# A change to a kernel

A Trainium2 kernel in raw Bass. Each change is traced through the code before it is run; then its result is given, and at the end why.

## The inputs

From the reference program:

~~~python
kernel_name = 'mk_adaln_attn_ffn_d1_seqx_r8_5ad9c4'
~~~

The reference program's inputs, by name, type and shape:

~~~text
x: float32 [128, 32, 256]
cond_2048: float32 [128, 256]
L0_cond_rms_weight: float32 [256]
L0_cond_Wk: float32 [256, 256]
L0_cond_Wo: float32 [256, 256]
L0_cond_ln_gamma: float32 [256]
L0_cond_ln_beta: float32 [256]
L0_attn_W_attn: float32 [256, 768]
L0_attn_b_attn: float32 [768]
L0_attn_W_proj: float32 [256, 256]
L0_attn_b_proj: float32 [256]
L0_cond2_W_ih: float32 [256, 768]
L0_cond2_W_hh: float32 [256, 768]
L0_cond2_b_ih: float32 [768]
L0_cond2_b_hh: float32 [768]
L0_ffn_weight: float32 [256, 256]
L0_ffn_scale_weight: float32 [256]
L0_ffn_bias: float32 [256]
~~~

## The kernel

This version passes the check below. Parts that the changes do not touch are left out, as marked.

~~~python
from contextlib import ExitStack
import numpy as np
import concourse.bass as bass
from concourse import mybir
ALU = mybir.AluOpType
ACT = mybir.ActivationFunctionType
AX_X = mybir.AxisListType.X
F32 = mybir.dt.float32
I32 = mybir.dt.int32
F32R = mybir.dt.float32r
B, S, E = 128, 32, 256
NH, HD = 32, 8
NBLK = 8
P = 128
C = E // P
TB = P // S
GT = 4
GB = GT * TB
NG = B // GB
NT = B // TB
# ... lines 21 to 25 left out
GC = GT * P
GH = 2
TH = GT // GH
# ... lines 29 to 42 left out
def shape_constants():
# ... lines 44 to 46 left out
    fill = np.tile(np.where(causal, 0.0, MASKED - (k - q) * slope), (TB, 1))
    keep = np.tile(causal.astype(np.float32), (TB, 1))
    key = np.tile(np.exp((np.arange(S) - (S - 1)) * slope), P // S)[:, None]
    member = np.zeros((P, MH), np.float32)
    share = np.zeros((P, GC), np.float32)
# ... lines 52 to 58 left out
NCONST = K_SHARE + GC
def adaln_attn_gru_ffn(nc, x_tok, x_feat, cond_t, wkwo, wqkv, wp, wih, whh, wf, vecs, rows, consts, v_dram, out):
    ctx = ExitStack()
    with ctx:
        def sb(name, shape, dt=F32):
            return ctx.enter_context(nc.sbuf_tensor(name, shape, dt))
        def sem(name):
            return ctx.enter_context(nc.semaphore(name))
        xf = sb("xf", [P, C, NG, S, GB])
        yT_r = [sb(f"yT_r{k}", [P, C, GC], F32R) for k in range(2)]
# ... lines 69 to 75 stand in the diff
        blk_pair = sb("blk_pair", [P, C, NBLK, 2, GB])
        ssq = sb("ssq", [P, 1])
        dotq = sb("dotq", [P, 1])
        rinv = sb("rinv", [P, 1])
        cs = sb("cs", [P, 1])
        cT = sb("cT", [1, P])
        cmx = sb("cmx", [1, GB])
        csum = sb("csum", [1, GB])
        ra = sb("ra", [P, MH])
        share_r = sb("share_r", [P, GC], F32R)
        proj_r = sb("proj_r", [P, E], F32R)
        st = sb("st", [P, GT, 6])
        mv = sb("mv", [P, GT, 2])
        rstd = sb("rstd", [P, GT])
        centre = sb("centre", [P, GT])
        minus_half = sb("minus_half", [P, GT])
        minus_one = sb("minus_one", [P, GT])
        carrier = sb("carrier", [P, 3])
# ... lines 94 to 100 stand in the diff
        brz = sb("brz", [P, 4])
        row = sb("row", [P, NROW, E])
        bq = sb("bq", [P, C])
        b_out = sb("b_out", [P, C])
# ... lines 105 to 112 stand in the diff
            kbd = attention_only.enter_context(nc.sbuf_tensor("kbd", [P, C, KH, GC], F32))
            vbd = attention_only.enter_context(nc.sbuf_tensor("vbd", [P, HG + 1, GH, TB, TH * VW], F32))
            qn = attention_only.enter_context(nc.sbuf_tensor("qn", [P, 2, C, GC], F32))
            kn = attention_only.enter_context(nc.sbuf_tensor("kn", [P, C, GC], F32))
# ... lines 117 to 124 stand in the diff
        zg = sb("zg", [P, C, B])
        zc = sb("zc", [P, C, B])
        zh = sb("zh", [P, C, B])
        npre = sb("npre", [P, C, B])
        ng = sb("ng", [P, C, B])
        ost = sb("ost", [P, 2, C, 4 * B])
        x_r = [sb(f"x_r{k}", [P, C, S * B], F32R) for k in range(2)]
        h_r = [sb(f"h_r{k}", [P, 2, C, 4 * B], F32R) for k in range(2)]
        ident = kst[:, K_ID:K_ID + P]
        keep = kst[:, K_KEEP:K_KEEP + S].bitcast(I32)
# ... lines 135 to 137 left out
        ps_s = ctx.enter_context(nc.psum_tensor("ps_s", [P, 1024], F32))
        ps_t = ctx.enter_context(nc.psum_tensor("ps_t", [P, 1024], F32))
        ps_o = ctx.enter_context(nc.psum_tensor("ps_o", [P, 512], F32))
        ps_m = ctx.enter_context(nc.psum_tensor("ps_m", [P, 512], F32))
        ps_a = ctx.enter_context(nc.psum_tensor("ps_a", [P, 1024], F32))
# ... lines 143 to 149 left out
        warm_zeros = sem("warm_zeros")
# ... lines 151 to 191 left out
        bv_mm = sem("bv_mm")
# ... lines 193 to 199 left out
        k_in = [sem("k_in0"), sem("k_in1")]
        v_in = [sem("v_in0"), sem("v_in1")]
        sc_mm = sem("sc_mm")
        sc_out = sem("sc_out")
        sc_max = sem("sc_max")
        sc_sub = [sem("sc_sub_dve"), sem("sc_sub_pool")]
        sc_exp = sem("sc_exp")
        pt_mm = sem("pt_mm")
        pt_out = sem("pt_out")
        pv_mm = sem("pv_mm")
# ... lines 210 to 216 stand in the diff
        g_r = sem("g_r")
        g_z = sem("g_z")
        g_n = sem("g_n")
        n_filled = sem("n_filled")
        s_r = sem("s_r")
        s_z = sem("s_z")
        zc_done = sem("zc_done")
        zh_done = sem("zh_done")
        rh_done = sem("rh_done")
        npre_done = sem("npre_done")
        n_done = sem("n_done")
        nz_done = sem("nz_done")
        h_done = sem("h_done")
        w_hi = sem("w_hi")
        w_lo = sem("w_lo")
        x_hi = sem("x_hi")
        x_lo = sem("x_lo")
        h_hi = sem("h_hi")
        h_lo = sem("h_lo")
        f_mm = sem("f_mm")
        f_out = sem("f_out")
# ... lines 238 to 243 stand in the diff
            return {"r": ps_s, "z": ps_t, "n": ps_a}[which][:, m * 512:(m + 1) * 512]
        def slot_of(which, m, t):
            return (t - FILL_OFFSET[which, m]) % 4
        def gate_part(which, m, t):
            slot = slot_of(which, m, t)
            return gate_bank(which, m)[:, slot * B:(slot + 1) * B]
        def x_pair(x, c, u):
            return x[:, c, 2 * u * B:(2 * u + 2) * B]
        def step_pair(c, u):
            return xf[:, c, :, 2 * u:2 * u + 2, :].rearrange("p g t b -> p t g b")
# ... lines 254 to 259 left out
        def _(sp):
            sp.dma_start(xf[:, :, 0, :, :].rearrange("p c t b -> p c (t b)"), x_feat[0]).then_inc(l_xf0[0], DMA)
# ... lines 262 to 265 left out
            sp.dma_start(xg[:, :, :], x_group(0)).then_inc(l_xg, DMA)
            sp.dma_start(w_qkv[:, :, :], wqkv).then_inc(l_attn, DMA)
            sp.dma_start(xf[:, :, 1, :, :].rearrange("p c t b -> p c (t b)"), x_feat[1]).then_inc(l_xf0[1], DMA)
            sp.dma_start(w_p[:, :, :], wp).then_inc(l_attn, DMA)
            sp.dma_start(xf[:, :, 2, :, :].rearrange("p c t b -> p c (t b)"), x_feat[2]).then_inc(l_xf0[2], DMA)
            for dst, src in ((w_ih, wih), (w_hh, whh), (w_f, wf)):
# ... lines 272 to 278 left out
            def save_v(k, half):
                sp.dma_start(v_dram[bass.ds(k, 1), half, :, :, :].rearrange("o h p n -> p (o h) n"),
                             vn[:, half, :, :]).then_inc(v_saved, DMA)
            def load_v(k, half):
                for h in range(HG):
                    sp.dma_start(vbd[32 * h:32 * h + 32, h, half, :, :],
                                 v_dram[bass.ds(k, 1), half, h, :, :].rearrange("o (b s) n -> s (o b) n", b=TB)
                                 ).then_inc(v_in[half], DMA)
            sp.wait_ge(z_done, 2)
            sp.dma_start(xg[:, :, :], x_group(1)).then_inc(l_xg, DMA)
# ... lines 289 to 297 left out
            def group_loads(g, norm_ahead, cond_ahead):
                if cond_ahead:
                    sp.wait_ge(blk_sum, C * g + 3 * C)
                    sp.dma_start(xf[:, :, bass.ds(g + 3, 1), :, :].rearrange("p c o t b -> p c (o t b)"),
                                 x_feat[bass.ds(g + 3, 1), :, :, :].rearrange("o p c n -> (o p) c n")
                                 ).then_inc(l_xf, DMA)
                if norm_ahead:
                    sp.wait_ge(z_done, 2 * g + 4)
                    sp.dma_start(xg[:, :, :], x_group(g + 2)).then_inc(l_xg, DMA)
# ... lines 307 to 321 left out
            for g in range(NG - 3):
                group_loads(g, True, True)
            group_loads(NG - 3, True, False)
            group_loads(NG - 2, False, False)
# ... lines 326 to 328 left out
            def store_last(half):
                f = QUADS - 1
                cols = slice(2 * half * B, (2 * half + 2) * B)
                sp.wait_ge(f_out, 4 * C * f + 4 * half + 4)
                sp.dma_start(out[f, :, :, cols], ost[:, f % 2, :, cols]).then_inc(stored[f % 2][half], DMA)
            for f in range(QUADS - 1):
                for m in range(C):
                    store(f, m)
            store_last(0)
            store_last(1)
            for q in range(2):
                for m in range(C):
# ... lines 341 to 347 stand in the diff
            nc.gpsimd.memset(proj_r[:, :].bitcast(F32), 0.0).then_inc(proj_zero, 1)
            nc.gpsimd.memset(kbd[:, :, :, :], 0.0).then_inc(zeroed, 1)
            pool.wait_ge(pool_consts, 3)
            def inverse_std(k):
                pool.wait_ge(bn_done, 2 * k + 2)
                pool.wait_ge(y_done, GT * k)
                nc.gpsimd.tensor_tensor(rstd[:, :], mv[:, :, 1], eps_t[:, :], ALU.add).then_inc(eps_added, 1)
                nc.gpsimd.tensor_tensor(centre[:, :], mv[:, :, 0], minus_one[:, :], ALU.mult).then_inc(mean_neg, 1)
                pool.wait_ge(eps_added, k + 1)
                nc.gpsimd.tensor_tensor(rstd[:, :], rstd[:, :], minus_half[:, :], ALU.pow).then_inc(std_done, 1)
# ... lines 358 to 363 left out
            def rest_of_y(k):
                for c in range(C):
                    pool.wait_ge(yt_hi, C * k + c + 1)
                    pool.wait_ge(yt_out, C * k + c + 1)
                    nc.gpsimd.tensor_tensor(yT_r[1][:, c, :], yT[:, c, :], yT_r[0][:, c, :],
                                            ALU.subtract).then_inc(yt_lo, 1)
            def block_sums(k):
                pool.wait_ge(l_xf, DMA * (k - 2))
                pool.wait_ge(kw_mm, k)
                for c in range(C):
                    four = xf[:, c, k, :, :].rearrange("p (n a w) b -> p n a w b", a=2, w=2)
                    nc.gpsimd.tensor_tensor(blk_pair[:, c, :, :, :], four[:, :, :, 0, :], four[:, :, :, 1, :],
                                            ALU.add).then_inc(blk_half, 1)
                for c in range(C):
                    pool.wait_ge(blk_half, C * (k - 3) + c + 1)
                    nc.gpsimd.tensor_tensor(blkT[:, c, :, :].rearrange("p b n -> p n b"), blk_pair[:, c, :, 0, :],
                                            blk_pair[:, c, :, 1, :], ALU.add).then_inc(blk_sum, 1)
# ... lines 381 to 386 left out
            def softmax_shift(n):
                _, kept, shifted, m = halves(n % 2)[1]
                pool.wait_ge(sc_max, 2 * n + 2)
                nc.gpsimd.tensor_tensor(shifted, kept, m.unsqueeze(2).to_broadcast([P, NH // 2, S]),
                                        ALU.subtract).then_inc(sc_sub[1], 1)
            softmax_shift(0)
            for g in range(NG):
                for i in range(GT):
                    n = GT * g + i
                    if i == 0 and g + 1 < NG:
                        rest_of_y(g + 1)
                    if i == 0 and g + 2 < NG:
                        inverse_rms(g + 2)
                    if n + 1 < NT:
                        softmax_shift(n + 1)
                    if i == 1 and g + 3 < NG:
                        block_sums(g + 3)
                    if i == 2 and g + 2 < NG:
                        inverse_std(g + 2)
        @block.scalar
        def _(act):
            def copy_out(dst, src):
                return nc.scalar.activation(dst, src, ACT.Copy)
            def cond_out(k, bank, first=False):
# ... lines 411 to 414 left out
                copy_out(kw_sb[:, :, :].rearrange("p a e -> p (a e)"), bank).then_inc(kw_out, 1)
            def round_proj(k, first=False):
# ... lines 417 to 421 left out
                copy_out(proj_r[0:MH, :], proj_ps).then_inc(proj_hi, 1)
# ... lines 423 to 425 left out
            def normalise_tokens(k, tiles=range(GT)):
# ... lines 427 to 438 left out
            def q_chunk(k, m):
                act.wait_ge(q_mm, C * k + m + 1)
                if m == 0 and k >= 2:
                    act.wait_ge(sc_mm, 2 * GT * (k - 1))
                nc.scalar.activation(qn[:, k % 2, m, :], ps_a[:, m * GC:(m + 1) * GC], ACT.Identity,
                                     bias=bq[:, m:m + 1], scale=SCALE).then_inc(q_out, 1)
            def k_chunk(k, m):
                act.wait_ge(k_mm, C * k + m + 1)
                if m == 0 and k >= 1:
                    for half in range(GH):
# ... lines 449 to 458 left out
            def softmax_exp(n, p):
                for h in range(2):
                    act.wait_ge(sc_sub[h], n + 1)
                    part = sc[:, p, h * 512:(h + 1) * 512]
                    nc.scalar.activation(part, part, ACT.Exp).then_inc(sc_exp, 1)
            def probs_out(n):
                for h in range(2):
                    act.wait_ge(pt_mm, 2 * n + h + 1)
                    act.wait_ge(pv_mm, n)
                    copy_out(pT[:, h * HW:(h + 1) * HW, :].rearrange("p q n -> p (q n)"),
# ... lines 469 to 475 stand in the diff
            cond_exp(0)
            round_proj(0, first=True)
            act.wait_ge(l_attn, 2 * DMA)
# ... lines 479 to 484 stand in the diff
            transpose_out(0)
            act.wait_ge(w_ready, 1)
            q_chunk(0, 0)
            q_chunk(0, 1)
            cond_exp(1)
            k_chunk(0, 0)
            k_chunk(0, 1)
            v_half(0, 0)
            v_half(0, 1)
            round_proj(1)
# ... lines 495 to 497 left out
            def tile_step(g, i):
                n = GT * g + i
                last_group = g + 1 == NG
                if i == 0 and not last_group:
                    transpose_out(g + 1)
                if i == 1 and g + 2 < NG:
# ... lines 504 to 513 left out
                if i == 1 and g + 2 < NG:
                    round_proj(g + 2)
                if i == 2 and not last_group:
                    v_half(g + 1, 0)
                    v_half(g + 1, 1)
                if i == 3 and g + 2 < NG:
                    normalise_tokens(g + 2)
                if n + 1 < NT:
                    softmax_exp(n + 1, (n + 1) % 2)
                if i == 3 and g + 3 < NG:
                    cond_out(g + 3, ps_a[:, 0:512])
# ... lines 525 to 530 stand in the diff
                    else:
                        copy_out(w_f_r[0][:, :, :], w_f[:, :, :]).then_inc(w_hi, 1)
            for g in range(NG):
                for i in range(GT):
                    tile_step(g, i)
            attn_out(NT - 1)
            def gates(t):
                for gate, dst, mm, done, b0 in (("r", rg, g_r, s_r, 0), ("z", zg, g_z, s_z, 2)):
                    act.wait_ge(mm, t + 1)
                    for c in range(C):
                        nc.scalar.activation(dst[:, c, :], gate_part(gate, c, t), ACT.Sigmoid,
                                             bias=brz[:, b0 + c:b0 + c + 1]).then_inc(done, 1)
                for c in range(C):
                    act.wait_ge(npre_done, C * t + c + 1)
                    nc.scalar.activation(ng[:, c, :], npre[:, c, :], ACT.Tanh).then_inc(n_done, 1)
            def round_state(t):
                f, slot = t // 4, t % 4
                if slot == 0 and f >= 2:
                    act.wait_ge(f_mm, 2 * f - 2)
                act.wait_ge(h_done, C * t + C)
                copy_out(h_r[0][:, f % 2, :, slot * B:(slot + 1) * B], hT[:, t % 2, :, :]).then_inc(h_hi, 1)
            def round_input(u):
# ... lines 553 to 559 stand in the diff
            for t in range(S):
                gates(t)
                round_state(t)
                if t % 2 == 0 and t + 6 < S:
                    round_input(t // 2 + 3)
        @block.vector
        def _(dve):
            def block_sums(k, loaded, n, first=False):
                dve.wait_ge(loaded, n)
                if not first:
                    dve.wait_ge(kw_mm, k)
                for c in range(C):
                    src = xf[:, c, bass.ds(k, 1), :, :].rearrange("p o (n w) b -> p (o n) b w", w=S // NBLK)
                    nc.vector.tensor_reduce(blkT[:, c, :, :].rearrange("p b n -> p n b"), src,
                                            axis=AX_X, op=ALU.add).then_inc(blk_sum, 1)
# ... lines 575 to 578 left out
            def cond_sums(k):
                dve.wait_ge(kw_out, k + 1)
                keys = kw_sb[:, 0, :]
                nc.vector.tensor_tensor_reduce(out=junk[:, 0, :], in0=keys, in1=keys, scale=1.0, scalar=0.0,
                                               op0=ALU.mult, op1=ALU.add, accum_out=ssq[:, :]).then_inc(kw_red, 1)
                nc.vector.tensor_tensor_reduce(out=junk[:, 1, :], in0=keys, in1=wqr[:, :], scale=1.0, scalar=0.0,
                                               op0=ALU.mult, op1=ALU.add, accum_out=dotq[:, :]).then_inc(kw_red, 1)
                dve.wait_ge(kw_red, 2 * k + 2)
                nc.vector.tensor_scalar(rinv[:, :], ssq[:, :], 1.0 / E, EPS, ALU.mult, ALU.add).then_inc(c_mean, 1)
# ... lines 588 to 592 left out
            def cond_shift(k):
# ... lines 594 to 596 left out
                nc.vector.tensor_tensor(cTv, row_ps, cmx[:, :].unsqueeze(2).to_broadcast([1, GB, NBLK]),
                                        ALU.subtract).then_inc(c_sub, 1)
            def cond_normalise(k):
                dve.wait_ge(c_exp, k + 1)
                nc.vector.tensor_reduce(csum[:, :], cTv, axis=AX_X, op=ALU.add).then_inc(c_sum, 1)
# ... lines 602 to 610 left out
            def rest_of_proj(k):
                dve.wait_ge(proj_hi, k + 1)
                nc.vector.tensor_tensor(proj_r[LO_ROW:MH, :], proj_ps[LO_ROW:MH, :], proj_r[LO_ROW:MH, :],
                                        ALU.subtract).then_inc(proj_lo, 1)
            def add_proj(k):
                dve.wait_ge(l_xg, DMA * (k + 1))
                for h in range(2):
# ... lines 618 to 620 left out
                    nc.vector.tensor_tensor(y[:, 2 * h:2 * h + 2, :].rearrange("p t e -> p (t e)"),
                                            xg[:, 2 * h:2 * h + 2, :].rearrange("p t e -> p (t e)"),
                                            ps_a[:, h * 512:(h + 1) * 512], ALU.add).then_inc(z_done, 1)
            def token_stats(k):
                for i in range(GT):
                    dve.wait_ge(z_done, 2 * k + i // 2 + 1)
                    last = nc.vector.bn_stats(st[:, i, :], y[:, i, :])
                last.then_inc(bn_done, 1)
            def mean_and_variance(k):
                dve.wait_ge(bn_done, 2 * k + 1)
                nc.vector.memset(carrier[:, 2:3], 0.0)
                for i in range(GT):
                    last = nc.vector.bn_aggr(mv[:, i, :], st[:, i, :])
                last.then_inc(bn_done, 1)
            def rest_of_weights(m):
                cols = slice(m * E, (m + 1) * E)
                dve.wait_ge(wqkv_hi, m + 1)
                nc.vector.tensor_tensor(w_qkv_r[1][:, :, cols], w_qkv[:, :, cols], w_qkv_r[0][:, :, cols],
                                        ALU.subtract).then_inc(wqkv_lo, 1)
# ... lines 640 to 652 left out
            def softmax_shift(n, p):
                _, kept, shifted, m = halves(p)[0]
                dve.wait_ge(sc_max, 2 * n + 1)
                nc.vector.tensor_tensor(shifted, kept, m.unsqueeze(2).to_broadcast([P, NH // 2, S]),
                                        ALU.subtract).then_inc(sc_sub[0], 1)
            def normalise(n):
                dve.wait_ge(pv_mm, n + 1)
                o5 = ps_o[:, 0:NQ * 40].rearrange("p (q s d) -> p q s d", q=NQ, s=HG + 1)
                nc.vector.reciprocal(rden[:, :].rearrange("p (q s) -> p q s", s=HG),
                                     o5[:, :, HG, 0:HG]).then_inc(den_inv, 1)
                dve.wait_ge(den_inv, n + 1)
                nc.vector.tensor_tensor(
# ... lines 665 to 677 stand in the diff
                1).to_broadcast([P, NH, S])).then_inc(filled, 1)
            cond_scores(0)
            cond_shift(0)
            cond_normalise(0)
            select_blocks(0)
            nc.vector.memset(ones, 0.0).then_inc(filled, 1)
            rest_of_proj(0)
            rest_of_weights(0)
            block_sums(1, l_xf0[1], DMA)
            add_proj(0)
            token_stats(0)
            mean_and_variance(0)
# ... lines 690 to 695 stand in the diff
                last = nc.vector.tensor_copy(slot, key_factor[32 * h:32 * h + 32, :].unsqueeze(1).to_broadcast(
                    [32, GT * TB * NQ, 1]))
            last.then_inc(zeroed, 1)
            cond_sums(1)
            cond_scores(1)
            cond_shift(1)
            cond_normalise(1)
            dve.wait_ge(bv_mm, 1)
            nc.vector.tensor_tensor(b_out[:, :], ps_s[:, 0:C], vec[:, V_BPROJ:V_BPROJ + C],
                                    ALU.add).then_inc(b_out_done, 1)
# ... lines 706 to 715 left out
            nc.vector.tensor_tensor(w_f[:, :, :], w_f[:, :, :],
                                    row[:, R_FSC, :].unsqueeze(1).to_broadcast([P, C, E]), ALU.mult).then_inc(w_ready, 1)
            nc.vector.tensor_tensor(brz[:, :], vec[:, V_BIH:V_BIH + 4], vec[:, V_BHH:V_BHH + 4],
                                    ALU.add).then_inc(w_ready, 1)
            def rest_of_gru_weights(i):
                w, w_r = (w_ih[:, i, :], [r[:, i, :] for r in w_ih_r]) if i < C else (
                    w_f[:, :, :], [r[:, :, :] for r in w_f_r])
                dve.wait_ge(w_hi, i + 1)
                nc.vector.tensor_tensor(w_r[1], w, w_r[0], ALU.subtract).then_inc(w_lo, 1)
            def tile_step(g, i):
                n = GT * g + i
                norm_ahead = g + 2 < NG
                if n > 0:
                    normalise(n - 1)
                if norm_ahead and i == 1:
                    cond_shift(g + 2)
                if norm_ahead and i == 2:
# ... lines 733 to 738 stand in the diff
                    cond_normalise(g + 2)
                if norm_ahead and i == 2:
                    token_stats(g + 2)
                if n + 1 < NT:
                    softmax_max(n + 1, (n + 1) % 2)
                if norm_ahead and i == 1:
                    select_blocks(g + 2)
                if n + 1 < NT:
                    softmax_shift(n + 1, (n + 1) % 2)
                if norm_ahead and i == 2:
                    mean_and_variance(g + 2)
                if norm_ahead and i == 0:
# ... lines 751 to 765 stand in the diff
                if t == 0:
                    dve.wait_ge(n_filled, C)
                for c in range(C):
                    dve.wait_ge(s_r, C * t + c + 1)
                    nc.vector.scalar_tensor_tensor(rg[:, c, :], ps_o[:, c * B:(c + 1) * B],
                                                   vec[:, V_BHH + 4 + c:V_BHH + 5 + c], rg[:, c, :],
                                                   ALU.add, ALU.mult).then_inc(rh_done, 1)
                for c in range(C):
                    dve.wait_ge(rh_done, C * t + c + 1)
                    nc.vector.scalar_tensor_tensor(npre[:, c, :], gate_part("n", c, t),
                                                   vec[:, V_BIH + 4 + c:V_BIH + 5 + c], rg[:, c, :],
                                                   ALU.add, ALU.add).then_inc(npre_done, 1)
                dve.wait_ge(s_z, C * t + C)
                nc.vector.tensor_scalar(zc[:, :, :], zg[:, :, :], -1.0, 1.0, ALU.mult, ALU.add).then_inc(zc_done, 1)
# ... lines 780 to 785 left out
                for c in range(C):
                    dve.wait_ge(nz_done, C * t + c + 1)
                    nc.vector.tensor_tensor(new[:, c, :], ng[:, c, :], zh[:, c, :], ALU.add).then_inc(h_done, 1)
            def rest_of_state(t):
                f, part = t // 4, slice(t % 4 * B, (t % 4 + 1) * B)
                dve.wait_ge(h_hi, t + 1)
                nc.vector.tensor_tensor(h_r[1][:, f % 2, :, part], hT[:, t % 2, :, :], h_r[0][:, f % 2, :, part],
                                        ALU.subtract).then_inc(h_lo, 1)
            def rest_of_input(u):
                for c in range(C):
                    dve.wait_ge(x_hi, C * u + c + 1)
                    lo, hi = (x_pair(x, c, u).rearrange("p (t g b) -> p t g b", t=2, g=NG)
                              for x in (x_r[1], x_r[0]))
                    nc.vector.tensor_tensor(lo, step_pair(c, u), hi, ALU.subtract).then_inc(x_lo, 1)
            def emit_step(f, m, e, src):
                nc.vector.scalar_tensor_tensor(
                    ost[:, f % 2, m, e * B:(e + 1) * B].rearrange("p (g b) -> p g b", g=NG),
                    src.rearrange("p (g b) -> p g b", g=NG),
                    vec[:, V_FFNB + m:V_FFNB + m + 1], xf[:, m, :, 4 * f + e, :],
                    ALU.add, ALU.add).then_inc(f_out, 1)
            def emit(f, m):
                if f >= 2:
                    dve.wait_ge(stored[f % 2][m], DMA * (f // 2))
                dve.wait_ge(f_mm, C * f + m + 1)
                for e in range(4):
                    emit_step(f, m, e, ps_m[:, e * B:(e + 1) * B])
            def emit_last(half, bank):
                f = QUADS - 1
                dve.wait_ge(f_mm, C * f + half + 1)
                if half == 0:
                    for m in range(C):
                        dve.wait_ge(stored[f % 2][m], DMA * (f // 2))
# ... lines 818 to 824 stand in the diff
                state(t)
                rest_of_state(t)
                f = t // 4 - 1
                if f >= 0 and t % 4 == 1:
                    emit(f, 0)
                if f >= 0 and t % 4 == 2:
                    emit(f, 1)
                if t % 2 == 0 and t + 6 < S:
                    rest_of_input(t // 2 + 3)
            emit_last(0, ps_m)
            emit_last(1, gate_bank("r", 0))
        @block.tensor
        def _(pe):
            def block_product(k, bank, c):
                pe.wait_ge(blk_sum, C * k + C)
                last = nc.tensor.matmul(bank, blkT[:, c, :, :].rearrange("p b n -> p (b n)"), w_kwo[:, c, :],
                                        start=(c == 0), stop=(c == C - 1))
                if c == C - 1:
                    last.then_inc(kw_mm, 1)
# ... lines 844 to 856 left out
            def spread_proj(k):
                pe.wait_ge(proj_lo, k + 1)
                for i in range(GT):
                    last = nc.tensor.matmul(ps_a[:, i * E:(i + 1) * E], share_r[:, i * P:(i + 1) * P],
                                            proj_r[:, :], start=True, stop=True)
                    if i % 2:
                        last.then_inc(r_mm, 1)
            def transpose_y(k, sums_ahead=True):
# ... lines 865 to 867 left out
                for c in range(C):
                    for i in range(GT):
                        pe.wait_ge(y_done, GT * k + i + 1)
                        last = nc.tensor.transpose(ps_a[:, c * 512 + i * P:c * 512 + (i + 1) * P],
                                                   y[:, i, c * P:(c + 1) * P], ident)
                    last.then_inc(yt_mm, 1)
            def project_qk(k, first_col, done, m):
                bank = ps_a[:, m * GC:(m + 1) * GC]
                for a, b in ((0, 0), (1, 0), (0, 1)):
                    if b == 1:
                        pe.wait_ge(yt_lo, C * k + C)
                    for c in range(C):
                        last = nc.tensor.matmul(bank, w_qkv_r[a][:, c, first_col + m * P:first_col + (m + 1) * P],
                                                yT_r[b][:, c, :], start=(a == b == c == 0), stop=(b == 1 and c == C - 1))
                last.then_inc(done, 1)
            def project_v(k, h):
                for i in (2 * h, 2 * h + 1):
                    for c in range(C):
                        for a, b in ((0, 0), (1, 0), (0, 1)):
                            last = nc.tensor.matmul(ps_a[:, i * E:(i + 1) * E], yT_r[a][:, c, i * P:(i + 1) * P],
                                                    w_qkv_r[b][:, c, 2 * E:3 * E], start=(a == b == c == 0),
                                                    stop=(b == 1 and c == C - 1))
                last.then_inc(v_mm, 1)
            def value_bias():
                for m in range(C):
                    for c in range(C):
                        last = nc.tensor.matmul(ps_s[:, m:m + 1], w_p[:, c, m * P:(m + 1) * P],
                                                vec[:, V_BV + c:V_BV + c + 1], start=(c == 0), stop=(c == C - 1))
                last.then_inc(bv_mm, 1)
            def work_ahead(k, i, h):
# ... lines 898 to 901 left out
                elif i == 1:
                    pe.wait_ge(q_out, 2 * k + h + 1)
                    project_qk(k, E, k_mm, h)
                elif i == 2:
                    pe.wait_ge(k_out, 2 * k + h + 1)
                    if 0 < k < NG - 1:
                        pe.wait_ge(z_done, 2 * k + 2 + h + 1)
                    project_v(k, h)
            def scores(n, g, i, first=False):
# ... lines 911 to 914 left out
                for c in range(C):
                    for r in range(RH):
                        rows = slice(r * P // RH, (r + 1) * P // RH)
                        for b in range(TB):
                            cols = slice(i * P + b * S, i * P + (b + 1) * S)
                            out_cols = slice((r * C + c) * KH * S, (r * C + c + 1) * KH * S)
                            last = nc.tensor.matmul(ps_s[b * S:(b + 1) * S, out_cols], qn[rows, g % 2, c, cols],
                                                    kbd[rows, c, :, cols], start=True, stop=True,
                                                    tile_position=(r * P // RH, b * S))
                        if c == C - 1:
                            last.then_inc(sc_mm, 1)
            def transpose_probs(n, p, first=False):
                for h in range(2):
# ... lines 928 to 930 left out
                    for q in range(HW):
                        col = (h * HW + q) * P
                        last = nc.tensor.transpose(ps_t[:, col:col + P], sc[:, p, col:col + P], ident)
                    last.then_inc(pt_mm, 1)
            def probs_v(n, g, i):
                pe.wait_ge(v_in[i // 2], HG * DMA * (g + 1))
                pe.wait_ge(pt_out, 2 * n + 2)
                for q in range(NQ):
                    for b in range(TB):
                        col = i % TH * VW + q * HD
                        last = nc.tensor.matmul(
                            ps_o[32 * b:32 * b + 32, q * 40:(q + 1) * 40], pT[:, q, 32 * b:32 * b + 32],
                            vbd[:, :, i // TH, b, col:col + HD],
                            start=True, stop=True, tile_position=(0, 32 * b))
                last.then_inc(pv_mm, 1)
            def transpose_attn(n):
                pe.wait_ge(o_norm, n + 1)
# ... lines 948 to 964 stand in the diff
            block_products(0, ps_a[:, 0:512])
            keep_warm(5)
            pe.wait_ge(l_small, 3 * DMA)
            cond_row(0)
            keep_warm(4)
            cond_col(0)
            batch_proj(0)
            pe.wait_ge(share_ready, 1)
            spread_proj(0)
            block_products(1, ps_m[:, :])
# ... lines 975 to 991 left out
            scores(0, 0, 0, first=True)
            pe.wait_ge(z_done, 4)
            block_products(2, ps_a[:, 0:512])
            def tile_step(g, i):
                n = GT * g + i
                last_group, norm_ahead = g + 1 == NG, g + 2 < NG
                if i == 0 and not last_group:
                    transpose_y(g + 1, norm_ahead)
                if n + 1 < NT:
                    scores(n + 1, (n + 1) // GT, (n + 1) % GT)
# ... lines 1002 to 1009 stand in the diff
                    work_ahead(g + 1, i, 0)
                    work_ahead(g + 1, i, 1)
                if norm_ahead and i == 0:
                    cond_row(g + 2)
                if g + 3 < NG and i == 3:
                    pe.wait_ge(v_out, 2 * g + 4)
                    block_products(g + 3, ps_a[:, 0:512])
# ... lines 1017 to 1022 stand in the diff
                    spread_proj(g + 2)
            for g in range(NG):
# ... lines 1025 to 1031 stand in the diff
                        last = nc.tensor.matmul(dst, w_r[a][:, c, col:col + P], rhs_r[b][:, c, :],
                                                start=first, stop=(c == C - 1 and a == 1), skip_group_check=True)
                        first = False
                return last
            GATE_COL = {"r": 0, "z": E, "n": 2 * E}
            def from_input(gate, m, t, read):
                last = t
                while last + 1 < S and slot_of(gate, m, last + 1) != 0:
                    last += 1
                slots = slice(slot_of(gate, m, t) * B, (slot_of(gate, m, last) + 1) * B)
                pe.wait_ge(x_lo, C * (last // 2 + 1))
                if read is not None:
                    pe.wait_ge(*read)
                return exact_product(gate_bank(gate, m)[:, slots], w_ih_r, GATE_COL[gate] + m * P,
                                     [x[:, :, t * B:(last + 1) * B] for x in x_r])
            def from_state(t, gates):
                old = hT[:, (t + 1) % 2, :, :]
                for which in gates:
                    done = {"r": g_r, None: g_n, "z": g_z}[which]
                    col = {"r": 0, "z": E, None: 2 * E}[which]
                    for c in range(C):
                        for m in range(C):
                            dst = gate_part(which, m, t) if which else ps_o[:, m * B:(m + 1) * B]
                            last = nc.tensor.matmul(dst, w_hh[:, c, col + m * P:col + (m + 1) * P], old[:, c, :],
                                                    start=(which is None and c == 0 and m == 0), stop=(c == C - 1),
                                                    skip_group_check=True)
                    last.then_inc(done, 1)
            def ffn(f, m):
# ... lines 1060 to 1062 left out
                exact_product(ps_m[:, :], w_f_r, m * P, [h[:, f % 2, :, :] for h in h_r]).then_inc(f_mm, 1)
            def ffn_last(half, bank):
                f = QUADS - 1
                cols = slice(2 * half * B, (2 * half + 2) * B)
                pe.wait_ge(h_lo, 4 * f + 2 * half + 2)
                for m in range(C):
                    last = exact_product(bank[:, 2 * m * B:(2 * m + 2) * B], w_f_r, m * P,
                                         [h[:, f % 2, :, cols] for h in h_r], first=(m == 0))
                last.then_inc(f_mm, 1)
            def refill(t):
# ... lines 1073 to 1075 left out
                    from_input("z", 0, t + 1, (s_z, C * t + 1))
                if t % 4 == 0:
                    from_input("r", 1, t + 1, (s_r, C * t + 2))
                    from_input("z", 1, t + 1, (s_z, C * t + 2))
                if t % 4 == 1:
                    if f >= 0:
                        ffn(f, 0)
                    from_input("n", 0, t + 1, (npre_done, C * t + 1))
                if t % 4 == 2:
                    if f >= 0:
                        ffn(f, 1)
# ... lines 1087 to 1093 stand in the diff
            from_state(0, ("r",))
            for m in range(C):
                from_input("n", m, 0, None).then_inc(n_filled, 1)
            for m in (1, 0):
                from_input("z", m, 0, None)
            from_state(0, ("z",))
            refill(0)
            for t in range(1, S):
                pe.wait_ge(h_done, C * t)
                from_state(t, ("r", None, "z"))
                refill(t)
                if t == S - 1:
                    pe.wait_ge(f_out, 4 * C * (QUADS - 1))
                    ffn_last(0, ps_m)
            ffn_last(1, gate_bank("r", 0))
def kernel(x, cond_2048, L0_cond_rms_weight, L0_cond_Wk, L0_cond_Wo, L0_cond_ln_gamma, L0_cond_ln_beta,
# ... lines 1110 to 1118 left out
    def qk_cols(w):
        return w.reshape(-1, RH, C, KH, HD).transpose(0, 2, 1, 4, 3).reshape(-1, E)
    def v_cols(w):
        return w.reshape(-1, NQ, HG, HD).transpose(0, 2, 1, 3).reshape(-1, E)
    def feature(v):
        return v.reshape(-1, P).T
    vecs = np.concatenate([feature(a[n]) for n in (
        "L0_cond_ln_gamma", "L0_cond_ln_beta", "L0_attn_b_proj", "L0_ffn_bias", "L0_cond2_b_ih", "L0_cond2_b_hh")]
        + [feature(qk_cols(ba[0:E])[0]), feature(qk_cols(ba[E:2 * E])[0]), feature(ba[2 * E:])], 1)
    rows = np.stack([cond[1], a["L0_cond_rms_weight"], a["L0_ffn_scale_weight"]])
    ins = {
        "x_tok": x.reshape(B * S // P, P, E),
        "x_feat": x.reshape(NG, GB, S, C, P).transpose(0, 4, 3, 2, 1).reshape(NG, P, C, S * GB),
        "cond_t": chunks(cond.T),
        "wkwo": np.concatenate([chunks(a["L0_cond_Wk"].T), chunks(a["L0_cond_Wo"].T)], 2),
        "wqkv": np.concatenate([chunks(qk_cols(wa[:, 0:E])), chunks(qk_cols(wa[:, E:2 * E])),
                                chunks(v_cols(wa[:, 2 * E:]))], 2),
# ... lines 1136 to 1140 left out
        "rows": np.broadcast_to(rows[None], (P, NROW, E)),
# ... lines 1142 to 1149 left out
    out = nc.dram_tensor("out_feat", (QUADS, P, C, 4 * B), F32, kind="ExternalOutput").ap()
    v_dram = nc.dram_tensor("v_dram", (NG, GH, HG, P, TH * VW), F32, kind="Internal").ap()
# ... lines 1152 to 1154 left out
    return got.reshape(QUADS, P, C, 4, B).transpose(4, 0, 3, 2, 1).reshape(B, S, E)
~~~

## The check

Each version is built for the chip and then run in the instruction-level simulator with its race detector on. The run must end, and the outputs must be finite and agree with the reference within bounds. A version can fail by a data race, a semaphore race, a deadlock, NaN or inf, wrong values, a read of memory that it has not written, or a refusal by the build. The simulator fills memory that was never written with NaN and refuses most reads of bytes that still belong to an earlier tile.

## Change 1, to the kernel above

~~~diff
--- before.py
+++ after.py
@@ -69,7 +69,6 @@
         mx = sb("mx", [P, 2, NH])
         rden = sb("rden", [P, NH])
         on = sb("on", [P, E])
-        oT = sb("oT", [P, C, P])
         kw_sb = sb("kw_sb", [P, 2, E])
         junk = sb("junk", [P, 2, E])
         blkT = sb("blkT", [P, C, GB, NBLK])
@@ -94,7 +93,8 @@
         eps_t = sb("eps_t", [P, GT])
         wqr = sb("wqr", [P, E])
         w_kwo = sb("w_kwo", [P, C, 2 * E])
-        w_p, w_f = (sb(n, [P, C, E]) for n in ("w_p", "w_f"))
+        w_f = sb("w_f", [P, C, E])
+        w_p_r = [sb(f"w_p_r{k}", [P, C, E], F32R) for k in range(2)]
         w_ih = sb("w_ih", [P, C, 3 * E])
         w_hh = sb("w_hh", [P, C, 3 * E])
         vec = sb("vec", [P, NVEC])
@@ -105,8 +105,11 @@
         kst = sb("kst", [P, NCONST])
         hT = sb("hT", [P, 2, C, B])
         w_qkv_r = [sb(f"w_qkv_r{k}", [P, C, 3 * E], F32R) for k in range(2)]
-        with ExitStack() as first_group_only:
-            w_qkv = first_group_only.enter_context(nc.sbuf_tensor("w_qkv", [P, C, 3 * E], F32))
+        with ExitStack() as until_last_norm:
+            w_qkv = until_last_norm.enter_context(nc.sbuf_tensor("w_qkv", [P, C, 3 * E], F32))
+            w_p = until_last_norm.enter_context(nc.sbuf_tensor("w_p", [P, C, E], F32))
+            xg = until_last_norm.enter_context(nc.sbuf_tensor("xg", [P, GT, E], F32))
+            y = until_last_norm.enter_context(nc.sbuf_tensor("y", [P, GT, E], F32))
         w_ih_r = [sb(f"w_ih_r{k}", [P, C, 3 * E], F32R) for k in range(2)]
         w_f_r = [sb(f"w_f_r{k}", [P, C, E], F32R) for k in range(2)]
         with ExitStack() as attention_only:
@@ -117,8 +120,7 @@
             vn = attention_only.enter_context(nc.sbuf_tensor("vn", [P, GH, HG, TH * VW], F32))
             sc = attention_only.enter_context(nc.sbuf_tensor("sc", [P, 2, NH * S], F32))
             pT = attention_only.enter_context(nc.sbuf_tensor("pT", [P, NQ, P], F32))
-            xg = attention_only.enter_context(nc.sbuf_tensor("xg", [P, GT, E], F32))
-            y = attention_only.enter_context(nc.sbuf_tensor("y", [P, GT, E], F32))
+            oT_r = [attention_only.enter_context(nc.sbuf_tensor(f"oT_r{k}", [P, 2, C, 2 * P], F32R)) for k in range(2)]
             yT = attention_only.enter_context(nc.sbuf_tensor("yT", [P, C, GC], F32))
             masked = attention_only.enter_context(nc.sbuf_tensor("masked", [P, NH * S], F32))
         rg = sb("rg", [P, C, B])
@@ -210,7 +212,10 @@
         den_inv = sem("den_inv")
         o_norm = sem("o_norm")
         ot_mm = sem("ot_mm")
-        ot_out = sem("ot_out")
+        ot_hi = sem("ot_hi")
+        ot_lo = sem("ot_lo")
+        wp_hi = sem("wp_hi")
+        wp_lo = sem("wp_lo")
         x1_mm = sem("x1_mm")
         x1_out = sem("x1_out")
         w_ready = sem("w_ready")
@@ -238,6 +243,9 @@
         stored = [[sem(f"stored{q}_{m}") for m in range(C)] for q in range(2)]
         block = ctx.enter_context(nc.Block())
         proj_ps = ps_a[0:MH, 0:E]
+        zeros = oT_r[0][:, 0, 0, :].bitcast(F32)
+        def attn_pair(k, n):
+            return oT_r[k][:, n // 2 % 2, :, n % 2 * P:(n % 2 + 1) * P]
         def x_group(g):
             return x_tok[bass.ds(g * GT, GT), :, :].rearrange("t p e -> p t e")
         def gate_bank(which, m):
@@ -341,7 +349,7 @@
                     sp.wait_ge(stored[q][m], DMA * (QUADS // 2))
         @block.gpsimd
         def _(pool):
-            nc.gpsimd.memset(oT[:, :, :], 0.0).then_inc(warm_zeros, 1)
+            nc.gpsimd.memset(zeros, 0.0).then_inc(warm_zeros, 1)
             nc.gpsimd.memset(minus_half[:, :], -0.5).then_inc(pool_consts, 1)
             nc.gpsimd.memset(minus_one[:, :], -1.0).then_inc(pool_consts, 1)
             nc.gpsimd.memset(eps_t[:, :], EPS).then_inc(pool_consts, 1)
@@ -469,7 +477,9 @@
                              ps_t[:, h * 512:(h + 1) * 512]).then_inc(pt_out, 1)
             def attn_out(n):
                 act.wait_ge(ot_mm, n + 1)
-                copy_out(oT[:, :, :].rearrange("p c n -> p (c n)"), ps_m[:, 0:E]).then_inc(ot_out, 1)
+                if n % 2 == 0 and n >= 4:
+                    act.wait_ge(x1_mm, n - 2)
+                copy_out(attn_pair(0, n), ps_m[:, 0:E].rearrange("p (c n) -> p c n", c=C)).then_inc(ot_hi, 1)
             cond_out(0, ps_a[:, 0:512], first=True)
             act.wait_ge(l_small, 3 * DMA)
             copy_out(share_r[:, :], share).then_inc(share_ready, 1)
@@ -479,6 +489,7 @@
             for m in range(3):
                 cols = slice(m * E, (m + 1) * E)
                 copy_out(w_qkv_r[0][:, :, cols], w_qkv[:, :, cols]).then_inc(wqkv_hi, 1)
+            copy_out(w_p_r[0][:, :, :], w_p[:, :, :]).then_inc(wp_hi, 1)
             cond_out(1, ps_m[:, :])
             normalise_tokens(0)
             act.wait_ge(l_small, 3 * DMA)
@@ -525,6 +536,8 @@
                 if g == NG - 2 and i <= C:
                     if i == 0:
                         act.wait_ge(wqkv_lo, 3)
+                        act.wait_ge(wp_lo, 1)
+                        act.wait_ge(bv_mm, 1)
                         act.wait_ge(w_ready, 2)
                     if i < C:
                         copy_out(w_ih_r[0][:, i, :], w_ih[:, i, :]).then_inc(w_hi, 1)
@@ -553,7 +566,7 @@
                 for c in range(C):
                     copy_out(x_pair(x_r[0], c, u).rearrange("p (t g b) -> p t g b", t=2, g=NG), step_pair(c, u)
                              ).then_inc(x_hi, 1)
-            act.wait_ge(x1_out, C * (B // TB))
+            act.wait_ge(x1_out, B // TB)
             for u in range(3):
                 round_input(u)
             act.wait_ge(w_ready, 3)
@@ -665,13 +678,18 @@
                     on[:, :].rearrange("p (q s d) -> p q s d", q=NQ, s=HG), o5[:, :, 0:HG, :],
                     rden[:, :].rearrange("p (q s) -> p q s", s=HG).unsqueeze(3).to_broadcast([P, NQ, HG, HD]),
                     ALU.mult).then_inc(o_norm, 1)
-            def residual(n, g, i):
-                dve.wait_ge(x1_mm, n + 1)
-                for c in range(C):
-                    xs = xf[:, c, bass.ds(g, 1), :, i * TB:(i + 1) * TB].rearrange("p o t b -> p (o b) t")
-                    nc.vector.scalar_tensor_tensor(
-                        xs, ps_m[:, E + c * P:E + (c + 1) * P].rearrange("p (b t) -> p b t", b=TB),
-                        b_out[:, c:c + 1], xs, ALU.add, ALU.add).then_inc(x1_out, 1)
+            def rest_of_attn(n):
+                dve.wait_ge(ot_hi, n + 1)
+                nc.vector.tensor_tensor(attn_pair(1, n), ps_m[:, 0:E].rearrange("p (c n) -> p c n", c=C),
+                                        attn_pair(0, n), ALU.subtract).then_inc(ot_lo, 1)
+            def residual(j):
+                pair, m = j // 2, j % 2
+                g, b0 = pair // GH, pair % GH * 2 * TB
+                dve.wait_ge(x1_mm, j + 1)
+                xs = xf[:, m, g, :, b0:b0 + 2 * TB].rearrange("p t b -> p b t")
+                nc.vector.scalar_tensor_tensor(
+                    xs, ps_m[:, E:2 * E].rearrange("p (b t) -> p b t", b=2 * TB),
+                    b_out[:, m:m + 1], xs, ALU.add, ALU.add).then_inc(x1_out, 1)
             dve.wait_ge(wq_done, 1)
             cond_sums(0)
             nc.vector.tensor_copy(masked[:, :].rearrange("p (h k) -> p h k", k=S), kst[:, K_FILL:K_FILL + S].unsqueeze(
@@ -690,6 +708,8 @@
             nc.vector.tensor_scalar(bq[:, :], vec[:, V_BQ:V_BQ + C], SCALE, None, ALU.mult).then_inc(w_ready, 1)
             rest_of_weights(1)
             rest_of_weights(2)
+            dve.wait_ge(wp_hi, 1)
+            nc.vector.tensor_tensor(w_p_r[1][:, :, :], w_p[:, :, :], w_p_r[0][:, :, :], ALU.subtract).then_inc(wp_lo, 1)
             dve.wait_ge(filled, 2)
             for h in range(HG):
                 slot = ones[32 * h:32 * h + 32, :, h:h + 1]
@@ -733,6 +753,8 @@
                     add_proj(g + 2)
                 if n + 1 < NT:
                     softmax_mask(n + 1, (n + 1) % 2)
+                if n > 0:
+                    rest_of_attn(n - 1)
                 if norm_ahead and i == 0:
                     cond_sums(g + 2)
                 if norm_ahead and i == 1:
@@ -751,15 +773,17 @@
                     cond_scores(g + 2)
                 if g == NG - 2 and 0 < i:
                     rest_of_gru_weights(i - 1)
-                if n > 0:
-                    residual(n - 1, (n - 1) // GT, (n - 1) % GT)
+                if n > 1:
+                    residual(n - 2)
                 if norm_ahead and i == 1:
                     rest_of_proj(g + 2)
             for g in range(NG):
                 for i in range(GT):
                     tile_step(g, i)
             normalise(NT - 1)
-            residual(NT - 1, NG - 1, GT - 1)
+            rest_of_attn(NT - 1)
+            residual(NT - 2)
+            residual(NT - 1)
             def state(t):
                 old, new = hT[:, (t + 1) % 2, :, :], hT[:, t % 2, :, :]
                 dve.wait_ge(g_n, t + 1)
@@ -818,7 +842,7 @@
                 for m in range(C):
                     for e in range(2):
                         emit_step(f, m, 2 * half + e, bank[:, (2 * m + e) * B:(2 * m + e + 1) * B])
-            dve.wait_ge(x1_out, C * (B // TB))
+            dve.wait_ge(x1_out, B // TB)
             for u in range(3):
                 rest_of_input(u)
             for t in range(S):
@@ -948,17 +972,22 @@
                 for c in range(C):
                     last = nc.tensor.transpose(ps_m[:, c * P:(c + 1) * P], on[:, c * P:(c + 1) * P], ident)
                 last.then_inc(ot_mm, 1)
-            def project_out(n):
-                pe.wait_ge(ot_out, n + 1)
-                for m in range(C):
+            def project_out(j):
+                pair, m = j // 2, j % 2
+                pe.wait_ge(ot_lo, min(j + 2, NT))
+                if j == 0:
+                    pe.wait_ge(wp_lo, 1)
+                else:
+                    pe.wait_ge(x1_out, j)
+                for a, b in ((0, 0), (1, 0), (0, 1)):
                     for c in range(C):
-                        last = nc.tensor.matmul(ps_m[:, E + m * P:E + (m + 1) * P], w_p[:, c, m * P:(m + 1) * P],
-                                                oT[:, c, :], start=(c == 0), stop=(c == C - 1))
+                        last = nc.tensor.matmul(ps_m[:, E:2 * E], w_p_r[a][:, c, m * P:(m + 1) * P],
+                                                oT_r[b][:, pair % 2, c, :], start=(a == b == c == 0),
+                                                stop=(b == 1 and c == C - 1))
                 last.then_inc(x1_mm, 1)
             def keep_warm(products):
                 for _ in range(products):
-                    nc.tensor.matmul(ps_t[:, 0:256], oT[:, 0, :], oT[:, :, :].rearrange("p c n -> p (c n)"),
-                                     start=True, stop=True)
+                    nc.tensor.matmul(ps_t[:, 0:256], zeros[:, 0:P], zeros, start=True, stop=True)
             pe.wait_ge(warm_zeros, 1)
             keep_warm(6)
             pe.wait_ge(l_kwo, DMA)
@@ -1002,8 +1031,6 @@
                 if n > 0:
                     transpose_attn(n - 1)
                 transpose_probs(n, n % 2, first=(n == 0))
-                if n > 0:
-                    project_out(n - 1)
                 if norm_ahead and i == 1:
                     cond_col(g + 2)
                 if i < 3 and not last_group:
@@ -1017,6 +1044,8 @@
                 if norm_ahead and i == 1:
                     pe.wait_ge(k_out, 2 * g + 3)
                     batch_proj(g + 2)
+                if n > 1:
+                    project_out(n - 2)
                 probs_v(n, g, i)
                 if norm_ahead and i == 1:
                     pe.wait_ge(k_out, 2 * g + 4)
@@ -1025,7 +1054,8 @@
                 for i in range(GT):
                     tile_step(g, i)
             transpose_attn(NT - 1)
-            project_out(NT - 1)
+            for j in range(NT - 2, NT):
+                project_out(j)
             def exact_product(dst, w_r, col, rhs_r, first=True):
                 for c in range(C):
                     for a, b in ((0, 0), (0, 1), (1, 0)):
@@ -1087,7 +1117,7 @@
                     from_input("n", 1, t + 1, (npre_done, C * t + 2))
             pe.wait_ge(l_gru, 4 * DMA)
             from_state(0, (None,))
-            pe.wait_ge(x1_out, C * (B // TB))
+            pe.wait_ge(x1_out, B // TB)
             pe.wait_ge(w_lo, C + 1)
             for gate, m in (("r", 1), ("r", 0)):
                 from_input(gate, m, 0, None)
~~~

### Trace

1. Hunks in order.
- `oT` [P,C,P] goes; `w_p` leaves its place and `w_p_r` (two F32R copies) arrives.
- `w_qkv`, `w_p`, `xg`, `y` form one scope, later overlaid by `w_ih_r`, `w_f_r`.
- `oT_r` (two of [P,2,C,2P]) takes the place of `xg`, `y` in `attention_only`.
- `ot_out` becomes `ot_hi`/`ot_lo`; `wp_hi`/`wp_lo` are new.
- `zeros` is a view of `oT_r[0]`, and Pool memsets it.
- ACT: `attn_out` writes `attn_pair(0, n)`; the `w_p` split; two extra waits before the GRU weights; `x1_out` target B // TB.
- DVE: `rest_of_attn`, the `w_p` remainder, a per-pair `residual(j)` one tile later.
- PE: `project_out(j)` over two tiles, one output chunk, moved to before `probs_v`; `keep_warm` on `zeros`.

2. Constants: TB=4, GB=16, NG=8, NT=32, C=2, E=256. Space, in bytes per partition: `oT` -1024, `w_p` -2048, `w_p_r` +4096, so +1024. The first scope was 6144 under a 16384 overlay; it is now 6144+2048+4096+4096 = 16384, equal to 2*6144+2*2048. In `attention_only`, `oT_r` is 2*4096, the same as `xg`+`y`.

3. Does it still fit? `sc_mm` rises by RH per tile and ACT waits `2 * GT * (k - 1)`, so RH=2, KH=8; 40 columns of 8 give HG=4, NQ=8, and 64 columns per tile in `VW`. `attention_only`: 32768+20480+8192+4096+4096+8192+4096+8192+4096+4096 = 98304; the later scope needs 96256. Fixed part: `xf` 32768, `yT_r` 8192, `mx`/`rden`/`on` 1408, `kw_sb`/`junk` 4096, `blkT`/`blk_pair` 3072, `share_r`/`proj_r` 3072, `wqr` 1024, `w_kwo` 4096, `w_f` 2048, `w_p_r` 4096, `w_ih`/`w_hh` 12288, `row` 3072, `hT` 2048, `w_qkv_r` 12288, scope 16384: 109952. Small tiles are about 1.3 KB and `kst` about 3 KB (128+32+32+512 columns plus a few dozen). The total is near 212.5 thousand against about 212,800 (the Trainium skill's SBUF page gives about 208 KiB usable). `MH` and `K_SHARE` are not printed, so a few hundred bytes of margin cannot be proved; no overrun follows either.

4. Overlay of the first scope. Offsets: `w_qkv` 0-6144, `w_p` to 8192, `xg` to 12288, `y` to 16384. `w_ih_r[0]` covers `w_qkv`; `w_ih_r[1]` covers `w_p` and `xg`; `w_f_r` covers `y`. ACT writes `w_ih_r[0]` at g=6, i=0 and 1, after `wqkv_lo, 3`, `wp_lo, 1`, `bv_mm, 1`. DVE writes `w_ih_r[1]` at i=1,2 after `w_hi`, so after those waits; the last read of `xg` is its own `add_proj(7)` at g=5, i=2, and the last DMA into `xg` is x_group(7), which that call awaited.

5. Is `y` still read when `w_f_r[0]` is written at g=6, i=2? Its last readers are the transposes of `transpose_y(7)`, at g=6, i=0 on PE. ACT at that step runs `softmax_exp(25)`; its `sc_sub` chain comes from `scores(25)`, issued on PE after `transpose_y(7)`. The Trainium skill's PSUM page says matmuls start and complete in program order, so the transposes are finished. DVE's `w_f_r[1]` follows `w_hi` 3. Closed.

6. Split of `w_p`. ACT copies after `act.wait_ge(l_attn, 2 * DMA)`, which covers `w_qkv` and `w_p`. DVE subtracts after `wp_hi`; PE waits `wp_lo` at j=0. Every byte of `w_p_r` is written before a read.

7. `zeros` is [P,256]; `zeros[:, 0:P]` is 128 columns, both F32, output `ps_t[:, 0:256]`. Pool's memset covers exactly these bytes and `warm_zeros` orders it. `attn_out(0)` and `attn_out(1)` overwrite them after `ot_mm` 1 and 2, which PE raises after the warm products in the prologue. Legal.

8. `attn_pair` slots. n=4 writes slot 0, last used by tiles 0,1, read by j=0,1; the wait is `x1_mm` 2, so both are done. n=30 waits 28, covering j=26,27 for pair 13, the previous user of slot 1. Odd n follows its even partner on ACT. DVE's half follows `ot_hi`. `project_out(j)` needs tiles up to 2*(j//2)+1: j=0 waits `ot_lo` 2, j=1 waits 3, j=30 and 31 wait 32. Enough.

9. Bank `ps_m` holds both halves; does a PE write meet a read of the other half? At step n PE issues `transpose_attn(n-1)` after `o_norm` n. That increment follows on DVE `rest_of_attn(n-2)` and `residual(n-3)` of step n-1, and the former had waited for ACT's read. Then `project_out(n-2)` waits `ot_lo` n, so both reads of columns 0:E are over, and `x1_out` n-2, so the previous residual is over. `residual(n-2)` waits `x1_mm` n-1. At n=2: `ot_lo` 2, no `x1_out` wait, none needed. At the tail `project_out(31)` waits `x1_out` 31. The bank is passed strictly from one engine to the next.

10. One accumulation group: six matmuls, start only at a=b=c=0, stop at (0,1), c=1, no other `ps_m` write between. Operands [P,128] and [P,256] are both F32R, output 256 columns. The terms are hi·hi, lo·hi, hi·lo. `rest_of_attn` takes one PSUM and one SBUF input, legal for VectorE.

11. Deadlock? PE step n stalls in `project_out(n-2)` until DVE `rest_of_attn(n-1)`, which needs ACT `attn_out(n-1)`. The call stands in left-out ACT lines before `round_proj`, hence before `softmax_exp(n+1)`. Before `rest_of_attn`, DVE needs `pv_mm` n (previous PE step), `scores(n+1)`, at i=1 `c_row` from the earlier `cond_row`, and at i=2 `yt_mm` from the earlier `transpose_y` and `r_mm` from the earlier spread: all ahead on PE. At i=0 `cond_row(g+2)` needs `cond_scores`, which DVE issues before `residual(n-2)`. At i=1 `batch_proj` needs `select_blocks`, also before it; `rest_of_proj` comes after `residual(n-2)`, and only `spread_proj`, after `project_out`, needs it. ACT's added wait `x1_mm` n-2 was raised at PE step n-1. No cycle shows.

12. Residual indices: j=0: g=0, b0=0, m=0; j=3: b0=8, m=1; j=31: pair 15, g=7, b0=8, m=1. `xf` view [P,8,32] matches columns (b t); column n%2*P + 32b + t agrees. Increments of `x1_out`: 32 = B // TB, matching the three changed waits. Later writes over `oT_r` by `x_r` come after `x1_out` 32, hence after all `x1_mm`.

13. No fault is established. The riskiest access is PE's write of `ps_m[:, E:2E]` while ACT and DVE read the other half; `pe.wait_ge(ot_lo, min(j + 2, NT))` closes it. The remaining doubt is the tight SBUF total and the unseen place of `attn_out`. The forecast is a pass.

Verdict before the run: it passes the check (chance of passing: 86 in 100).

### Result

The version passed the check. It also gave the right result on a Trainium2 chip.

## Why change 1 passed

A near version failed with a data race:

~~~text
PsumBankConflict: PSUM bank conflict (core 0): Activation READ(ps_m) and the earlier PE WRITE(ps_m) both use PSUM bank 5, partitions 0-31, and nothing orders them: the earlier instruction is PE instruction #390 and engine Activation is only synchronized with PE instructions through #376.
Prior Instruction I-4284 :  PE Matmult out=[dt.float32@ps_m_set+256:[[512, 128], [1, 256]]] in=[dt.float32r@oT_r1_set+256:[[1024, 128], [1, 256]], dt.float32r@w_p_r0_set+256:[[512, 128], [1, 128]]] start_tensor_calc=False stop_tensor_calc=True tile_size=(128, 128) tile_position=(0, 0)  update:S[x1_mm]++1
[cut]
~~~

From that version to this one:

~~~diff
--- before.py
+++ after.py
@@ -754,4 +754,6 @@
                 if n + 1 < NT:
                     softmax_mask(n + 1, (n + 1) % 2)
+                if n > 0:
+                    rest_of_attn(n - 1)
                 if norm_ahead and i == 0:
                     cond_sums(g + 2)
@@ -772,8 +774,6 @@
                 if g == NG - 2 and 0 < i:
                     rest_of_gru_weights(i - 1)
-                if n > 0:
-                    rest_of_attn(n - 1)
-                if n > 2:
-                    residual(n - 3)
+                if n > 1:
+                    residual(n - 2)
                 if norm_ahead and i == 1:
                     rest_of_proj(g + 2)
@@ -782,5 +782,4 @@
                     tile_step(g, i)
             normalise(NT - 1)
-            residual(NT - 3)
             rest_of_attn(NT - 1)
             residual(NT - 2)
@@ -976,5 +975,5 @@
             def project_out(j):
                 pair, m = j // 2, j % 2
-                pe.wait_ge(ot_lo, 2 * pair + 2)
+                pe.wait_ge(ot_lo, min(j + 2, NT))
                 if j == 0:
                     pe.wait_ge(wp_lo, 1)
@@ -1033,6 +1032,4 @@
                     transpose_attn(n - 1)
                 transpose_probs(n, n % 2, first=(n == 0))
-                if n > 2:
-                    project_out(n - 3)
                 if norm_ahead and i == 1:
                     cond_col(g + 2)
@@ -1048,4 +1045,6 @@
                     pe.wait_ge(k_out, 2 * g + 3)
                     batch_proj(g + 2)
+                if n > 1:
+                    project_out(n - 2)
                 probs_v(n, g, i)
                 if norm_ahead and i == 1:
@@ -1056,5 +1055,5 @@
                     tile_step(g, i)
             transpose_attn(NT - 1)
-            for j in range(NT - 3, NT):
+            for j in range(NT - 2, NT):
                 project_out(j)
             def exact_product(dst, w_r, col, rhs_r, first=True):
~~~

The tight place is the bank of `ps_m`: columns 0:E take the transposes that ACT and DVE read, columns E:2E take `project_out`, which DVE reads in `residual`. The Trainium skill's PSUM page states the rule: two engines may not touch one bank and quadrant at once, disjoint columns included.

In this version `pe.wait_ge(ot_lo, min(j + 2, NT))` in `project_out(j)`, issued at step n=j+2, demands `rest_of_attn(n - 1)`, which itself waited `ot_hi` n. Both readers of the newest transpose are therefore done before PE writes the other half. `pe.wait_ge(x1_out, j)` covers the previous residual.

The near version waited `2 * pair + 2`. With j=n-3 and j even that is n-1 and asks only for tile n-2, while `transpose_attn(n - 1)` had just been issued. ACT's copy of that tile could read the bank during the projection. The message shows this: Activation reads `ps_m`, PE wrote it at `ps_m_set+256`, updating `x1_mm`, and Activation is synchronized only through an earlier PE instruction. `in=oT_r1_set+256` with `w_p_r0_set+256` is chunk c=1, m=0, so j is even, the case counted above. Moving `rest_of_attn` forward lets `softmax_max` and the rest of DVE's step come after it; the wait carries the ordering.

The trace in hindsight. The forecast was right. Step 9 decided it: `ot_lo` n and `x1_out` n-2 before `project_out(n-2)`, recounted and correct. Step 5 holds: `scores(25)` raises `sc_mm` on completion, and matmuls complete in program order, so the earlier transposes are finished. Step 10's "no other `ps_m` write between" holds, since PE issues the six matmuls in a row. Step 4's "`w_ih_r[1]` covers `w_p` and `xg`" holds, since both run from 6144 to 12288. Step 12 is false at "by `x_r`": by the printed shapes `oT_r` lies at 81920 to 90112 of its scope, while `x_r` ends at 79872 and `h_r` covers 79872 to 96256. ACT and DVE write `h_r` after the same `x1_out` waits, so its conclusion stands.

Step 3 left the SBUF total open and step 11 the unseen call of `attn_out`; the pass settles both for this build and the simulated run, and the chip run gave the right result.

To carry over. When two uses share one PSUM bank at different columns, check that the writing engine's wait covers every reader of the newest data in the other half, not only the tile its own operands need.
